# A change to a kernel

A Trainium2 kernel in raw Bass. Each change is traced through the code before it is run; then its result is given, and at the end why.

## The inputs

From the reference program:

~~~python
kernel_name = 'mk_dlrm_tower_d1_rec_r8_57a5f0'
~~~

The reference program's inputs, by name, type and shape:

~~~text
dense_ctx: float32 [1024, 16]
ids: int32 [1024, 16]
tbl_0: float32 [1250, 256]
tbl_1: float32 [1250, 256]
tbl_2: float32 [1250, 256]
tbl_3: float32 [12500, 256]
tbl_4: float32 [12500, 256]
tbl_5: float32 [1000, 256]
tbl_6: float32 [12500, 256]
tbl_7: float32 [1250, 256]
tbl_8: float32 [12500, 256]
tbl_9: float32 [12500, 256]
tbl_10: float32 [1250, 256]
tbl_11: float32 [1250, 256]
tbl_12: float32 [12500, 256]
tbl_13: float32 [1250, 256]
tbl_14: float32 [12500, 256]
tbl_15: float32 [1250, 256]
W_top1: float32 [64, 512]
b_top1: float32 [512]
W_top2: float32 [512, 256]
b_top2: float32 [256]
W_top3: float32 [256, 1]
L0_rec_Ws: float32 [3, 16, 256]
L0_rec_bs: float32 [3, 16]
~~~

## The kernel

This version passes the check below.

~~~python
import concourse.bass as bass
from concourse import mybir
from contextlib import ExitStack
def dlrm_tower(nc, dense_ctx, ids, tables, W_top1, b_top1, W_top2, b_top2, W_top3, layer_W, layer_b, out):
    fp32 = mybir.dt.float32
    i32 = mybir.dt.int32
    ALU = mybir.AluOpType
    ACT = mybir.ActivationFunctionType
    AX = mybir.AxisListType
    B, F = ids.shape
    L, O, E = layer_W.shape
    T = B // 128
    H = E // 128
    HB = H * 128
    D = dense_ctx.shape[1]
    C1 = W_top1.shape[1] // 128
    C2 = W_top2.shape[1] // 128
    KIN = L * O + D
    G8 = 128 // O
    NP = F // 2
    POOL_ROWS = [(0, 1, 15), (1, 2, 14), (12, 13, 3)]
    VEC_FIELDS = [14, 13, 11, 10, 9, 8, 7, 6, 5, 4, 3, 2]
    QUAD = 4
    RING_1 = 44
    RING = 44
    vec_segments = []
    at = 0
    for f in VEC_FIELDS:
        g, left = f + 1, F - 1 - f
        while left:
            n = min(left, RING_1 - at) if at < RING_1 else left
            vec_segments.append((f, g, n, at if at < RING_1 else at - RING_1, at))
            g, left, at = g + n, left - n, at + n
    VEC_PAIRS = at
    POOL_PAIRS = sum(n for _, _, n in POOL_ROWS)
    assert VEC_PAIRS + POOL_PAIRS == F * (F - 1) // 2 and VEC_PAIRS - RING_1 == RING
    NV = len(vec_segments)
    NPOOL = len(POOL_ROWS)
    VQ, PQ = VEC_PAIRS // QUAD, POOL_PAIRS // QUAD
    V0, V1, DIAG, PROJ, V2, P0, V3, P1, V4, V5 = range(10)
    USES = 10
    SETS = {V0: [("v", q) for q in range(0, 4)], V1: [("v", q) for q in range(4, 8)],
            DIAG: [("d", q) for q in range(4)], V2: [("v", q) for q in range(8, 12)],
            P0: [("p", q) for q in range(0, 4)], V3: [("v", q) for q in range(12, 16)],
            P1: [("p", q) for q in range(4, PQ)], V4: [("v", q) for q in range(16, 20)],
            V5: [("v", q) for q in range(20, VQ)]}
    ORDER = sorted(SETS)
    NS = len(ORDER)
    RELUED = 5
    SQUARES = 2
    FPS = F // SQUARES
    OPERANDS = [7, 6, 5, 4, 3, 2, 1]
    NOP = len(OPERANDS)
    def set_pairs(u):
        return QUAD * len(SETS[u]) // 4
    def operand_at(m, p):
        return (m + NOP * p) % 2
    def last_segment(f_list):
        return max(i for i, s in enumerate(vec_segments) if s[0] in f_list)
    freed_after = [last_segment([f for f in VEC_FIELDS if f // 2 == n]) + 1 for n in OPERANDS]
    def segments_before_quad(q):
        need = QUAD * (q + 1)
        return min(i for i, s in enumerate(vec_segments) if s[4] + s[2] >= need) + 1
    def pool_rows_before_quad(q):
        total = 0
        for i, (_, _, n) in enumerate(POOL_ROWS):
            total += n
            if total >= QUAD * (q + 1):
                return i + 1
    def ring_guard(seg):
        _, _, n, slot, number = seg
        first_turn = number < RING_1
        readers = []
        for u, quads in SETS.items():
            for kind, q in quads:
                if kind != "v":
                    continue
                for s in range(QUAD * q, QUAD * q + QUAD):
                    turn1 = s < RING_1
                    if turn1 != first_turn and slot <= (s if turn1 else s - RING_1) < slot + n:
                        readers.append(u)
        return (1 if first_turn else 0), max(readers) if readers else None
    CH = 4
    OC = O // CH
    def count(per_tile, t, n):
        return per_tile * (t + 2) + n
    ctx = ExitStack()
    with ctx:
        def sb(name, shape, dt=fp32):
            return ctx.enter_context(nc.sbuf_tensor(name, shape, dt))
        def ps(name, shape):
            return ctx.enter_context(nc.psum_tensor(name, shape, fp32))
        def sem(name):
            return ctx.enter_context(nc.semaphore(name))
        ids_sb = sb("ids_sb", [128, 2, F], i32)
        X = [sb(f"X{p}", [128, F, E]) for p in range(2)]
        XT = [sb(f"XT{p}", [128, F, HB]) for p in range(2)]
        vec_pairs = sb("vec_pairs", [128, RING, HB])
        pool_pairs = sb("pool_pairs", [128, POOL_PAIRS, HB])
        squares = sb("squares", [128, F, HB])
        relued = sb("relued", [128, RELUED, 512])
        partial = sb("partial", [128, 4, 128])
        proj = sb("proj", [128, 4, 128])
        cross = sb("cross", [128, O, F * F])
        mlp_in = [sb(f"mlp_in{p}", [128, KIN]) for p in range(2)]
        mlp_inT = sb("mlp_inT", [KIN, 128])
        hidden1 = sb("hidden1", [128, C1, 128])
        hidden2 = sb("hidden2", [128, C2, 128])
        tick_word = sb("tick_word", [1, 1])
        y_row = sb("y_row", [1, 2, 128])
        ident = sb("ident", [128, 128])
        pick_in_32 = sb("pick_in_32", [128, 32])
        spread32 = sb("spread32", [O, 4, 32])
        layer_rows = sb("layer_rows", [L * O, E])
        bias_in = sb("bias_in", [O, 1])
        WT = sb("WT", [128, H, 64])
        bias0 = sb("bias0", [128, 2])
        bias12 = sb("bias12", [128, 2 * O])
        w1 = sb("w1", [KIN, C1, 128])
        w2 = sb("w2", [128, C1, C2 * 128])
        w3 = sb("w3", [128, C2])
        b1 = sb("b1", [128, C1])
        b2 = sb("b2", [128, C2])
        turn_bank = ps("turn_bank", [128, 512])
        operand_bank = [ps(f"operand_bank{i}", [128, 512]) for i in range(2)]
        work_bank = [ps(f"work_bank{i}", [128, 512]) for i in range(2)]
        sum_bank = ps("sum_bank", [128, 512])
        proj_bank = ps("proj_bank", [128, 512])
        misc_bank = ps("misc_bank", [128, 512])
        z0_ps = misc_bank[:, 0:O]
        mlp_inT_ps = misc_bank[0:KIN, 128:256]
        ids_in = [sem(f"ids_in{p}") for p in range(2)]
        dense_in = [sem(f"dense_in{p}") for p in range(2)]
        y_out = [sem(f"y_out{p}") for p in range(2)]
        gathered = [sem(f"gathered{f}") for f in range(F)]
        weights_in = sem("weights_in")
        mlp_weights_in = sem("mlp_weights_in")
        tick = sem("tick")
        const_pool = sem("const_pool")
        const_vec = sem("const_vec")
        setup_vec = sem("setup_vec")
        setup_pe = sem("setup_pe")
        setup_act = sem("setup_act")
        turned = sem("turned")
        xt_ready = sem("xt_ready")
        operand_ready = sem("operand_ready")
        vec_done = sem("vec_done")
        pool_done = sem("pool_done")
        squared = sem("squared")
        work_filled = sem("work_filled")
        work_drained = sem("work_drained")
        set_summed = sem("set_summed")
        sums_copied = sem("sums_copied")
        z0_ready = sem("z0_ready")
        z0_kept = sem("z0_kept")
        proj_ready = sem("proj_ready")
        crossed = sem("crossed")
        cross_summed = sem("cross_summed")
        mlp_pe = sem("mlp_pe")
        mlp_act = sem("mlp_act")
        MA = C1 + C2 + 2
        block = ctx.enter_context(nc.Block())
        def steps(step):
            step(0, 0, 0, True, True, False)
            with nc_loop[0](0, (T - 2) // 2) as i:
                step(2 * i + 1, 1, i, True, True, True)
                step(2 * i + 2, 0, i, True, True, True)
            step(T - 1, 1, (T - 2) // 2, True, False, True)
            step(T, 0, (T - 2) // 2, False, False, True)
        nc_loop = [None]
        @block.sync
        def _(sp):
            def fetch_ids(t, p, first):
                if not first:
                    sp.wait_ge(turned, NP * (t - 1))
                sp.dma_start(ids_sb[:, p, :], ids[bass.ds(t * 128, 128), :]).then_inc(ids_in[p], 16)
            def fetch_dense(t, p, first):
                if not first:
                    sp.wait_ge(mlp_pe, count(4, t - 2, 1))
                sp.dma_start(mlp_in[p][:, L * O:KIN],
                             dense_ctx[bass.ds(t * 128, 128), :]).then_inc(dense_in[p], 16)
            def store(t, p):
                sp.wait_ge(mlp_act, count(MA, t, MA))
                sp.dma_start(out[bass.ds(t * 128, 128), :].rearrange("b o -> o b"),
                             y_row[0:1, p, :]).then_inc(y_out[p], 16)
            fetch_ids(0, 0, True)
            for p in range(2):
                sp.nop().then_inc(y_out[p], 16)
            fetch_ids(1, 1, True)
            sp.dma_start(layer_rows[:, :], layer_W.rearrange("l o e -> (l o) e")).then_inc(weights_in, 16)
            sp.dma_start(bias12[:, :], layer_b.rearrange("l o -> (l o)")[None, O:L * O]
                         .to_broadcast([128, 2 * O])).then_inc(weights_in, 16)
            with nc.allow_non_contiguous_dma(reason="16 biases, once"):
                sp.dma_start(bias_in[:, :], layer_b[0:1, :].rearrange("l o -> o l")).then_inc(weights_in, 16)
            fetch_dense(0, 0, True)
            fetch_dense(1, 1, True)
            sp.dma_start(w1[:, :, :], W_top1.rearrange("k (c n) -> k c n", n=128)).then_inc(mlp_weights_in, 16)
            sp.dma_start(w2[:, :, :], W_top2.rearrange("(c k) n -> k c n", k=128)).then_inc(mlp_weights_in, 16)
            with nc.allow_non_contiguous_dma(reason="768 biases and 256 weights, once"):
                sp.dma_start(w3[:, :], W_top3.rearrange("(c k) o -> k (c o)", k=128)).then_inc(mlp_weights_in, 16)
                sp.dma_start(b1[:, :], b_top1.rearrange("(c k) -> k c", k=128)).then_inc(mlp_weights_in, 16)
                sp.dma_start(b2[:, :], b_top2.rearrange("(c k) -> k c", k=128)).then_inc(mlp_weights_in, 16)
            with sp.Fori(0, (T - 2) // 2) as i:
                fetch_ids(2 * i + 2, 0, False)
                fetch_ids(2 * i + 3, 1, False)
                fetch_dense(2 * i + 2, 0, False)
                store(2 * i, 0)
                fetch_dense(2 * i + 3, 1, False)
                store(2 * i + 1, 1)
            store(T - 2, 0)
            store(T - 1, 1)
            for p in range(2):
                sp.wait_ge(y_out[p], 16 * (T // 2 + 1))
        @block.gpsimd
        def _(pool):
            def take_waits(n):
                pool.wait_ge(const_pool, 2)
                if not (isinstance(n, int) and n == 0):
                    pool.wait_ge(tick, n)
                pool.tensor_tensor(tick_word[:, :], ident[0:1, 0:1], ident[0:1, 0:1], ALU.mult).then_inc(tick, 1)
            def gathers(t, p, k):
                first = isinstance(k, int) and k == 0
                pool.wait_ge(ids_in[p], 16 * (k + 1))
                if not first:
                    for f in range(F):
                        pool.wait_ge(gathered[f], 16 * t)
                    pool.wait_ge(turned, NP * (t - 1))
                    pool.wait_ge(operand_ready, NOP * (t - 2) + NOP // 2 + 1)
                    take_waits(2 * (t - 2))
                elif t == 1:
                    for f in range(F):
                        pool.wait_ge(gathered[f], 16)
                for f in reversed(range(F)):
                    if f == F // 2 - 1 and not first:
                        pool.wait_ge(operand_ready, NOP * (t - 1))
                        take_waits(2 * (t - 2) + 1)
                    pool.indirect_dma_start(
                        X[p][:, f, :], None, tables[f][:, :],
                        bass.IndirectOffsetOnAxis(ap=ids_sb[:, p, f:f + 1], axis=0)).then_inc(gathered[f], 16)
            def pairs(t, p):
                at = 0
                pool.wait_ge(xt_ready, NP * (t + 1))
                if not (isinstance(t, int) and t == 0):
                    pool.wait_ge(work_filled, USES * t)
                for f, g, n in POOL_ROWS:
                    pool.tensor_tensor(pool_pairs[:, at:at + n, :],
                                       XT[p][:, f:f + 1, :].to_broadcast([128, n, HB]),
                                       XT[p][:, g:g + n, :], ALU.mult).then_inc(pool_done, 1)
                    at += n
            pool.memset(ident[:, :], 0.0).then_inc(const_pool, 1)
            gathers(0, 0, 0)
            pool.wait_ge(const_pool, 1)
            pool.affine_select(out=ident[:, :], in_=ident[:, :], compare_op=ALU.not_equal, fill=1.0,
                               base=0, pattern=[[-1, 128]], channel_multiplier=1).then_inc(const_pool, 1)
            gathers(1, 1, 0)
            pairs(0, 0)
            with pool.Fori(0, (T - 2) // 2) as i:
                gathers(2 * i + 2, 0, i + 1)
                pairs(2 * i + 1, 1)
                gathers(2 * i + 3, 1, i + 1)
                pairs(2 * i + 2, 0)
            pairs(T - 1, 1)
        @block.scalar
        def _(act):
            def turn_copy(t, p, n, first=False):
                m = NP - 1 - n
                act.wait_ge(turned, NP * t + m + 1)
                if m == 0 and not first:
                    act.wait_ge(vec_done, NV * (t - 1))
                    act.wait_ge(pool_done, NPOOL * (t - 1))
                    act.wait_ge(squared, SQUARES * (t - 1))
                    act.wait_ge(work_filled, USES * (t - 2) + PROJ + 1)
                act.activation(XT[p][:, 2 * n:2 * n + 2, :], turn_bank[:, :], ACT.Copy).then_inc(xt_ready, 1)
            def square(t, p, i, first):
                if i == 0:
                    act.wait_ge(xt_ready, NP * (t + 1))
                    if not first:
                        act.wait_ge(work_filled, USES * (t - 1) + DIAG + 1)
                act.activation(squares[:, i * FPS:(i + 1) * FPS, :], XT[p][:, i * FPS:(i + 1) * FPS, :],
                               ACT.Square).then_inc(squared, 1)
            def relu_set(t, u, first):
                s = ORDER.index(u)
                act.wait_ge(work_filled, USES * t + u + 1)
                if s >= RELUED:
                    act.wait_ge(set_summed, NS * t + s - RELUED + 1)
                elif not first:
                    act.wait_ge(set_summed, NS * t)
                cols = 128 * set_pairs(u)
                twice = u != DIAG
                act.activation(relued[:, s % RELUED, 0:cols], work_bank[u % 2][:, 0:cols], ACT.Relu,
                               bias=bias0[:, 1:2] if twice else bias0[:, 0:1],
                               scale=2.0 if twice else 1.0).then_inc(work_drained, 1)
            def copy_sums(t):
                act.wait_ge(set_summed, NS * (t + 1))
                act.activation(partial[:, :, :], sum_bank[:, :], ACT.Copy).then_inc(sums_copied, 1)
            def copy_proj(t, first):
                act.wait_ge(work_filled, USES * t + PROJ + 1)
                if not first:
                    act.wait_ge(proj_ready, t)
                act.activation(proj[:, :, :], work_bank[PROJ % 2][:, :], ACT.Copy).then_inc(work_drained, 1)
            def sum_cross(t, p, l, c):
                act.wait_ge(crossed, count(2 * CH, t, CH * l + c + 1))
                for o in range(OC * c, OC * c + OC):
                    last = act.activation(cross[:, o, :], cross[:, o, :], ACT.Relu,
                                          bias=bias12[:, O * l + o:O * l + o + 1],
                                          accum_out=mlp_in[p][:, O * (l + 1) + o:O * (l + 1) + o + 1])
                last.then_inc(cross_summed, 1)
            def mlp(t, p, k, part):
                act.wait_ge(mlp_pe, count(4, t, part + 1))
                if part == 0:
                    act.activation(mlp_inT[:, :], mlp_inT_ps, ACT.Copy).then_inc(mlp_act, 1)
                elif part == 1:
                    for c in range(C1):
                        act.activation(hidden1[:, c, :], turn_bank[:, c * 128:(c + 1) * 128], ACT.Relu,
                                       bias=b1[:, c:c + 1]).then_inc(mlp_act, 1)
                elif part == 2:
                    for c in range(C2):
                        act.activation(hidden2[:, c, :], turn_bank[:, c * 128:(c + 1) * 128], ACT.Relu,
                                       bias=b2[:, c:c + 1]).then_inc(mlp_act, 1)
                else:
                    act.wait_ge(y_out[p], 16 * (k + 1))
                    act.activation(y_row[0:1, p, :], turn_bank[0:1, 256:384], ACT.Copy).then_inc(mlp_act, 1)
            def step(t, p, k, front, fetch, back):
                first = isinstance(t, int) and t == 0
                q = 1 - p
                if back:
                    copy_sums(t - 1)
                if front:
                    square(t, p, 0, first)
                if back:
                    sum_cross(t - 1, q, 0, 0)
                    sum_cross(t - 1, q, 0, 1)
                if front:
                    relu_set(t, V0, first)
                if fetch:
                    turn_copy(t + 1, q, 7, first)
                if back:
                    sum_cross(t - 1, q, 0, 2)
                    sum_cross(t - 1, q, 0, 3)
                if fetch:
                    turn_copy(t + 1, q, 6)
                if front:
                    relu_set(t, V1, first)
                    square(t, p, 1, first)
                    relu_set(t, DIAG, first)
                    copy_proj(t, first)
                if fetch:
                    turn_copy(t + 1, q, 5)
                    turn_copy(t + 1, q, 4)
                if back:
                    sum_cross(t - 1, q, 1, 0)
                    sum_cross(t - 1, q, 1, 1)
                if front:
                    relu_set(t, V2, first)
                if fetch:
                    turn_copy(t + 1, q, 3)
                if back:
                    sum_cross(t - 1, q, 1, 2)
                if front:
                    relu_set(t, P0, first)
                if fetch:
                    turn_copy(t + 1, q, 2)
                if back:
                    sum_cross(t - 1, q, 1, 3)
                if fetch:
                    turn_copy(t + 1, q, 1)
                if front:
                    relu_set(t, V3, first)
                if fetch:
                    turn_copy(t + 1, q, 0)
                if front:
                    relu_set(t, P1, first)
                if back:
                    mlp(t - 1, q, k, 0)
                    mlp(t - 1, q, k, 1)
                if front:
                    relu_set(t, V4, first)
                if back:
                    mlp(t - 1, q, k, 2)
                if front:
                    relu_set(t, V5, first)
                if back:
                    mlp(t - 1, q, k, 3)
            act.wait_ge(setup_pe, 1)
            act.wait_ge(const_vec, 1)
            for h in range(H):
                act.activation(WT[:, h, 0:O], work_bank[0][:, 48 * h:48 * h + O], ACT.Copy).then_inc(setup_act, 1)
                act.activation(WT[:, h, 2 * O:4 * O], work_bank[0][:, 48 * h + O:48 * h + 3 * O],
                               ACT.Copy).then_inc(setup_act, 1)
            for i in range(2):
                act.activation(bias0[:, i:i + 1], work_bank[0][:, 128:129], ACT.Copy,
                               scale=1.0 + i).then_inc(setup_act, 1)
            act.wait_ge(setup_act, 6)
            act.wait_ge(mlp_weights_in, 80)
            act.nop().then_inc(cross_summed, 2 * 2 * CH)
            act.nop().then_inc(mlp_act, 2 * MA)
            for n in reversed(range(NP)):
                turn_copy(0, 0, n, True)
            nc_loop[0] = act.Fori
            steps(step)
        @block.tensor
        def _(pe):
            def turn(t, p, n, first=False):
                m = NP - 1 - n
                for f in (2 * n + 1, 2 * n):
                    pe.wait_ge(gathered[f], 16 * (t + 1))
                if not (first and m == 0):
                    pe.wait_ge(xt_ready, NP * t + m)
                if m == 0 and not first:
                    pe.wait_ge(mlp_act, count(MA, t - 3, MA))
                for i in range(2):
                    for h in range(H):
                        last = pe.transpose(turn_bank[:, 256 * i + 128 * h:256 * i + 128 * h + 128],
                                            X[p][:, 2 * n + i, 128 * h:128 * h + 128], ident[:, :])
                last.then_inc(turned, 1)
            def operand(t, p, m, first=False):
                n = OPERANDS[m]
                if m >= 2:
                    pe.wait_ge(vec_done, NV * t + freed_after[m - 2])
                elif not first:
                    pe.wait_ge(vec_done, NV * (t - 1) + freed_after[NOP - 2 + m])
                for f in (2 * n, 2 * n + 1):
                    pe.wait_ge(gathered[f], 16 * (t + 1))
                for i in range(2):
                    for h in range(H):
                        last = pe.transpose(
                            operand_bank[operand_at(m, p)][:, 256 * i + 128 * h:256 * i + 128 * h + 128],
                            X[p][:, 2 * n + i, 128 * h:128 * h + 128], ident[:, :])
                last.then_inc(operand_ready, 1)
            def wait_work_bank(t, u, first):
                if not (first and u < 2):
                    pe.wait_ge(work_drained, USES * t + u - 1)
            def contract(t, u, first):
                wait_work_bank(t, u, first)
                for kind in ("v", "p", "d"):
                    quads = [q for k, q in SETS[u] if k == kind]
                    if quads and kind == "v":
                        pe.wait_ge(vec_done, NV * t + segments_before_quad(quads[-1]))
                    elif quads and kind == "p":
                        pe.wait_ge(pool_done, NPOOL * t + pool_rows_before_quad(quads[-1]))
                    elif quads:
                        pe.wait_ge(squared, SQUARES * (t + 1))
                for h in range(H):
                    n = set_pairs(u)
                    for j in range(4):
                        kind, q = SETS[u][n * j // QUAD]
                        slot = QUAD * q + n * j % QUAD
                        if kind == "v" and slot >= RING_1:
                            slot -= RING_1
                        src = {"v": vec_pairs, "p": pool_pairs, "d": squares}[kind]
                        last = pe.matmul(work_bank[u % 2][32 * j:32 * j + 32, 0:128 * n], WT[:, h, 0:32],
                                         src[:, slot:slot + n, 128 * h:128 * h + 128],
                                         start=(h == 0), stop=(h == H - 1))
                last.then_inc(work_filled, 1)
            def add_sets(t, uses, first):
                s = ORDER.index(uses[-1])
                pe.wait_ge(work_drained, USES * t + uses[-1] + 1)
                if uses[0] == ORDER[0] and not first:
                    pe.wait_ge(sums_copied, t)
                for u in uses:
                    s = ORDER.index(u)
                    j = s % 4
                    cols = 128 * set_pairs(u)
                    pe.matmul(sum_bank[32 * j:32 * j + 32, 0:cols], pick_in_32[:, :], relued[:, s % RELUED, 0:cols],
                              start=(s < 4), stop=(s + 4 >= NS)).then_inc(set_summed, 1)
            def project(t, p, first):
                wait_work_bank(t, PROJ, first)
                for h in range(H):
                    for j in range(4):
                        last = pe.matmul(work_bank[PROJ % 2][32 * j:32 * j + 32, :], WT[:, h, 32:64],
                                         XT[p][:, 4 * j:4 * j + 4, 128 * h:128 * h + 128],
                                         start=(h == 0), stop=(h == H - 1))
                last.then_inc(work_filled, 1)
            def turn_proj(t):
                pe.wait_ge(work_drained, USES * t + PROJ + 1)
                pe.wait_ge(crossed, count(2 * CH, t - 1, 2 * CH))
                for i in range(4):
                    last = pe.transpose(proj_bank[:, 128 * i:128 * i + 128], proj[:, i, :], ident[:, :])
                last.then_inc(proj_ready, 1)
            def finish_z0(t):
                pe.wait_ge(sums_copied, t + 1)
                pe.wait_ge(z0_kept, count(1, t - 1, 1))
                for k in range(4):
                    last = pe.matmul(z0_ps, partial[:, k, :], pick_in_32[:, 0:O], start=(k == 0), stop=(k == 3))
                last.then_inc(z0_ready, 1)
            def mlp(t, p, k, part):
                if part == 0:
                    pe.wait_ge(cross_summed, count(2 * CH, t, 2 * CH))
                    pe.wait_ge(z0_kept, count(1, t, 1))
                    pe.wait_ge(dense_in[p], 16 * (k + 1))
                    pe.matmul(mlp_inT_ps, mlp_in[p][:, :], ident[:, :], start=True, stop=True).then_inc(mlp_pe, 1)
                elif part == 1:
                    pe.wait_ge(mlp_act, count(MA, t, 1))
                    pe.wait_ge(xt_ready, NP * T if isinstance(t, int) and t >= T - 2 else NP * (t + 3))
                    for c in range(C1):
                        last = pe.matmul(turn_bank[:, c * 128:(c + 1) * 128], w1[:, c, :], mlp_inT[:, :],
                                         start=True, stop=True)
                    last.then_inc(mlp_pe, 1)
                elif part == 2:
                    pe.wait_ge(mlp_act, count(MA, t, 1 + C1))
                    for m in range(C2):
                        for c in range(C1):
                            last = pe.matmul(turn_bank[:, m * 128:(m + 1) * 128], w2[:, c, m * 128:(m + 1) * 128],
                                             hidden1[:, c, :], start=(c == 0), stop=(c == C1 - 1))
                    last.then_inc(mlp_pe, 1)
                else:
                    pe.wait_ge(mlp_act, count(MA, t, 1 + C1 + C2))
                    for m in range(C2):
                        last = pe.matmul(turn_bank[0:1, 256:384], w3[:, m:m + 1], hidden2[:, m, :],
                                         start=(m == 0), stop=(m == C2 - 1))
                    last.then_inc(mlp_pe, 1)
            def step(t, p, k, front, fetch, back):
                first = isinstance(t, int) and t == 0
                q = 1 - p
                if front and not first:
                    operand(t, p, 2)
                    operand(t, p, 3)
                if back:
                    finish_z0(t - 1)
                if front:
                    if not first:
                        operand(t, p, 4)
                    contract(t, V0, first)
                if fetch:
                    turn(t + 1, q, 7)
                if front and not first:
                    operand(t, p, 5)
                if fetch:
                    turn(t + 1, q, 6)
                if front:
                    contract(t, V1, first)
                    contract(t, DIAG, first)
                    project(t, p, first)
                if fetch:
                    turn(t + 1, q, 5)
                if front:
                    operand(t, p, 6)
                if fetch:
                    turn(t + 1, q, 4)
                if front:
                    contract(t, V2, first)
                if fetch:
                    turn(t + 1, q, 3)
                if front:
                    add_sets(t, (V0, V1, DIAG, V2), first)
                    contract(t, P0, first)
                if fetch:
                    turn(t + 1, q, 2)
                if front:
                    turn_proj(t)
                if fetch:
                    turn(t + 1, q, 1)
                if front:
                    contract(t, V3, first)
                if fetch:
                    turn(t + 1, q, 0)
                    operand(t + 1, q, 0)
                if front:
                    contract(t, P1, first)
                if back:
                    mlp(t - 1, q, k, 0)
                    mlp(t - 1, q, k, 1)
                if front:
                    contract(t, V4, first)
                if fetch:
                    operand(t + 1, q, 1)
                if back:
                    mlp(t - 1, q, k, 2)
                if front:
                    contract(t, V5, first)
                    add_sets(t, (P0, V3, P1, V4), first)
                if back:
                    mlp(t - 1, q, k, 3)
                if front:
                    add_sets(t, (V5,), first)
            pe.wait_ge(const_pool, 2)
            pe.wait_ge(const_vec, 1)
            pe.wait_ge(weights_in, 48)
            for h in range(H):
                pe.transpose(work_bank[0][:, 48 * h:48 * h + 48], layer_rows[:, 128 * h:128 * h + 128],
                             ident[0:L * O, 0:L * O])
            pe.matmul(work_bank[0][:, 128:129], spread32[:, :, :], bias_in[:, :], start=True,
                      stop=True).then_inc(setup_pe, 1)
            pe.nop().then_inc(mlp_pe, 2 * 4)
            pe.wait_ge(setup_act, 6)
            for m, n in enumerate(reversed(range(NP))):
                turn(0, 0, n, True)
                if m < 6:
                    operand(0, 0, m, True)
            pe.wait_ge(mlp_weights_in, 80)
            nc_loop[0] = pe.Fori
            steps(step)
        @block.vector
        def _(vec):
            def segments(t, p, fields, first):
                for i, seg in enumerate(vec_segments):
                    f, g, n, slot, _ = seg
                    if f not in fields:
                        continue
                    m = OPERANDS.index(f // 2)
                    vec.wait_ge(operand_ready, NOP * t + m + 1)
                    vec.wait_ge(xt_ready, NP * t + NP - (g // 2))
                    back, use = ring_guard(seg)
                    if use is not None and not (first and back):
                        vec.wait_ge(work_filled, USES * (t - back) + use + 1)
                    col = 256 * (f % 2)
                    vec.tensor_tensor(vec_pairs[:, slot:slot + n, :],
                                      operand_bank[operand_at(m, p)][:, None, col:col + HB].to_broadcast([128, n, HB]),
                                      XT[p][:, g:g + n, :], ALU.mult).then_inc(vec_done, 1)
            def keep_z0(t, p):
                vec.wait_ge(z0_ready, t + 1)
                vec.wait_ge(mlp_pe, count(4, t - 2, 1))
                vec.tensor_copy(mlp_in[p][:, 0:O], z0_ps).then_inc(z0_kept, 1)
            def cross_products(t, p, l):
                if l == 0:
                    vec.wait_ge(z0_kept, count(1, t, 1))
                    vec.wait_ge(proj_ready, t + 1)
                    vec.wait_ge(cross_summed, count(2 * CH, t - 1, 2 * CH))
                else:
                    vec.wait_ge(cross_summed, count(2 * CH, t, CH))
                z = mlp_in[p][:, None, O * l:O * l + O, None].to_broadcast([128, OC, O, F])
                P = proj_bank[:, :].rearrange("p (x l o) -> p l o x", l=2, o=O)
                for c in range(CH):
                    vec.tensor_tensor(cross[:, OC * c:OC * c + OC, :].rearrange("p o (g x) -> p o g x", x=F),
                                      z, P[:, l, OC * c:OC * c + OC, None, :].to_broadcast([128, OC, O, F]),
                                      ALU.mult).then_inc(crossed, 1)
            def step(t, p, k, front, fetch, back):
                first = isinstance(t, int) and t == 0
                if front:
                    segments(t, p, (14, 13, 11, 10, 9), first)
                if back:
                    keep_z0(t - 1, 1 - p)
                    cross_products(t - 1, 1 - p, 0)
                if front:
                    segments(t, p, (8, 7, 6), first)
                if back:
                    cross_products(t - 1, 1 - p, 1)
                if front:
                    segments(t, p, (5, 4, 3, 2), first)
            vec.memset(WT[:, :, :], 0.0).then_inc(setup_vec, 1)
            vec.wait_ge(const_pool, 2)
            vec.tensor_reduce(pick_in_32[:, :], ident[:, :].rearrange("p (j c) -> p c j", c=32),
                              AX.X, ALU.add).then_inc(setup_vec, 1)
            vec.tensor_copy(spread32[:, :, :], ident[0:O, None, 0:32].to_broadcast([O, 4, 32])).then_inc(setup_vec, 1)
            vec.wait_ge(setup_vec, 3)
            vec.nop().then_inc(const_vec, 1)
            vec.nop().then_inc(z0_kept, 2)
            vec.nop().then_inc(crossed, 2 * 2 * CH)
            nc_loop[0] = vec.Fori
            steps(step)
_TABLES = [f"tbl_{f}" for f in range(16)]
_INS = ["dense_ctx", "ids"] + _TABLES + ["W_top1", "b_top1", "W_top2", "b_top2", "W_top3", "L0_rec_Ws", "L0_rec_bs"]
_OUTS = [((1024, 1), "float32")]
def kernel(**inputs):
    import numpy as _np
    import concourse.bacc as _bacc
    from concourse import mybir as _mybir
    from concourse.bass_utils import run_bass_kernel_spmd as _run
    nc = _bacc.Bacc("TRN2", target_bir_lowering=False, num_devices=1)
    arrays, args = {}, {}
    for name in _INS:
        a = _np.ascontiguousarray(inputs[name])
        arrays[f"in_{name}"] = a
        args[name] = nc.dram_tensor(f"in_{name}", a.shape, _mybir.dt.from_np(a.dtype), kind="ExternalInput").ap()
    shape, dtype = _OUTS[0]
    y = nc.dram_tensor("out_y", shape, _mybir.dt.from_np(_np.dtype(dtype)), kind="ExternalOutput").ap()
    dlrm_tower(nc, args["dense_ctx"], args["ids"], [args[n] for n in _TABLES], args["W_top1"], args["b_top1"],
               args["W_top2"], args["b_top2"], args["W_top3"], args["L0_rec_Ws"], args["L0_rec_bs"], y)
    r = _run(nc, [arrays], core_ids=[0])
    return r.results[0]["out_y"]
~~~

## The check

Each version is built for the chip and then run in the instruction-level simulator with its race detector on. The run must end, and the outputs must be finite and agree with the reference within bounds. A version can fail by a data race, a semaphore race, a deadlock, NaN or inf, wrong values, a read of memory that it has not written, or a refusal by the build. The simulator fills memory that was never written with NaN and refuses most reads of bytes that still belong to an earlier tile. The race detector takes semaphore waits and drains, with what follows from them, as order. Queue order serves between TensorE's matmuls and transposes, except in the row-tile case below; on another engine it does not order a compute instruction's write after an earlier compute instruction's read, whatever the distance. It also counts as data races, when nothing orders them, two engines on one PSUM bank and 32-partition quadrant, reads included; two matmuls from different row tiles of one tiling mode into one bank and quadrant; and two Pool instructions in which different Q7 cores both read or both write the same 16 partitions, the cores being counted from each operand's start partition. A wait on an engine's compute instruction covers its earlier compute instructions. Most reads of SBUF or PSUM bytes last written under another tensor's name are refused, padding included.

## Change 1, to the kernel above

~~~diff
--- before.py
+++ after.py
@@ -18,8 +18,8 @@
     KIN = L * O + D
     G8 = 128 // O
     NP = F // 2
-    POOL_ROWS = [(0, 1, 15), (1, 2, 14), (12, 13, 3)]
-    VEC_FIELDS = [14, 13, 11, 10, 9, 8, 7, 6, 5, 4, 3, 2]
+    POOL_ROWS = [(0, 1, 15), (4, 5, 11), (12, 13, 3), (13, 14, 2), (14, 15, 1)]
+    VEC_FIELDS = [11, 10, 9, 8, 7, 6, 5, 3, 2, 1]
     QUAD = 4
     RING_1 = 44
     RING = 44
@@ -37,24 +37,22 @@
     NV = len(vec_segments)
     NPOOL = len(POOL_ROWS)
     VQ, PQ = VEC_PAIRS // QUAD, POOL_PAIRS // QUAD
-    V0, V1, DIAG, PROJ, V2, P0, V3, P1, V4, V5 = range(10)
+    DIAG, V0, PROJ, P0, V1, P1, V2, V3, V4, V5 = range(10)
     USES = 10
-    SETS = {V0: [("v", q) for q in range(0, 4)], V1: [("v", q) for q in range(4, 8)],
-            DIAG: [("d", q) for q in range(4)], V2: [("v", q) for q in range(8, 12)],
-            P0: [("p", q) for q in range(0, 4)], V3: [("v", q) for q in range(12, 16)],
-            P1: [("p", q) for q in range(4, PQ)], V4: [("v", q) for q in range(16, 20)],
+    SETS = {DIAG: [("d", q) for q in range(4)], V0: [("v", q) for q in range(0, 4)],
+            P0: [("p", q) for q in range(0, 4)], V1: [("v", q) for q in range(4, 8)],
+            P1: [("p", q) for q in range(4, PQ)], V2: [("v", q) for q in range(8, 12)],
+            V3: [("v", q) for q in range(12, 16)], V4: [("v", q) for q in range(16, 20)],
             V5: [("v", q) for q in range(20, VQ)]}
     ORDER = sorted(SETS)
     NS = len(ORDER)
     RELUED = 5
     SQUARES = 2
     FPS = F // SQUARES
-    OPERANDS = [7, 6, 5, 4, 3, 2, 1]
+    OPERANDS = [5, 4, 3, 2, 1, 0]
     NOP = len(OPERANDS)
     def set_pairs(u):
         return QUAD * len(SETS[u]) // 4
-    def operand_at(m, p):
-        return (m + NOP * p) % 2
     def last_segment(f_list):
         return max(i for i, s in enumerate(vec_segments) if s[0] in f_list)
     freed_after = [last_segment([f for f in VEC_FIELDS if f // 2 == n]) + 1 for n in OPERANDS]
@@ -179,13 +177,7 @@
                     sp.wait_ge(mlp_pe, count(4, t - 2, 1))
                 sp.dma_start(mlp_in[p][:, L * O:KIN],
                              dense_ctx[bass.ds(t * 128, 128), :]).then_inc(dense_in[p], 16)
-            def store(t, p):
-                sp.wait_ge(mlp_act, count(MA, t, MA))
-                sp.dma_start(out[bass.ds(t * 128, 128), :].rearrange("b o -> o b"),
-                             y_row[0:1, p, :]).then_inc(y_out[p], 16)
             fetch_ids(0, 0, True)
-            for p in range(2):
-                sp.nop().then_inc(y_out[p], 16)
             fetch_ids(1, 1, True)
             sp.dma_start(layer_rows[:, :], layer_W.rearrange("l o e -> (l o) e")).then_inc(weights_in, 16)
             sp.dma_start(bias12[:, :], layer_b.rearrange("l o -> (l o)")[None, O:L * O]
@@ -200,17 +192,15 @@
                 sp.dma_start(w3[:, :], W_top3.rearrange("(c k) o -> k (c o)", k=128)).then_inc(mlp_weights_in, 16)
                 sp.dma_start(b1[:, :], b_top1.rearrange("(c k) -> k c", k=128)).then_inc(mlp_weights_in, 16)
                 sp.dma_start(b2[:, :], b_top2.rearrange("(c k) -> k c", k=128)).then_inc(mlp_weights_in, 16)
-            with sp.Fori(0, (T - 2) // 2) as i:
-                fetch_ids(2 * i + 2, 0, False)
-                fetch_ids(2 * i + 3, 1, False)
+            fetch_ids(2, 0, False)
+            fetch_ids(3, 1, False)
+            with sp.Fori(0, (T - 4) // 2) as i:
                 fetch_dense(2 * i + 2, 0, False)
-                store(2 * i, 0)
+                fetch_ids(2 * i + 4, 0, False)
                 fetch_dense(2 * i + 3, 1, False)
-                store(2 * i + 1, 1)
-            store(T - 2, 0)
-            store(T - 1, 1)
-            for p in range(2):
-                sp.wait_ge(y_out[p], 16 * (T // 2 + 1))
+                fetch_ids(2 * i + 5, 1, False)
+            fetch_dense(T - 2, 0, False)
+            fetch_dense(T - 1, 1, False)
         @block.gpsimd
         def _(pool):
             def take_waits(n):
@@ -225,7 +215,7 @@
                     for f in range(F):
                         pool.wait_ge(gathered[f], 16 * t)
                     pool.wait_ge(turned, NP * (t - 1))
-                    pool.wait_ge(operand_ready, NOP * (t - 2) + NOP // 2 + 1)
+                    pool.wait_ge(operand_ready, NOP * (t - 2) + OPERANDS.index(F // 4) + 1)
                     take_waits(2 * (t - 2))
                 elif t == 1:
                     for f in range(F):
@@ -320,67 +310,67 @@
                 else:
                     act.wait_ge(y_out[p], 16 * (k + 1))
                     act.activation(y_row[0:1, p, :], turn_bank[0:1, 256:384], ACT.Copy).then_inc(mlp_act, 1)
+                    act.wait_ge(mlp_act, count(MA, t, MA))
+                    act.dma_start(out[bass.ds(t * 128, 128), :].rearrange("b o -> o b"),
+                                  y_row[0:1, p, :]).then_inc(y_out[p], 16)
             def step(t, p, k, front, fetch, back):
                 first = isinstance(t, int) and t == 0
                 q = 1 - p
                 if back:
                     copy_sums(t - 1)
                 if front:
-                    square(t, p, 0, first)
+                    relu_set(t, DIAG, first)
                 if back:
                     sum_cross(t - 1, q, 0, 0)
                     sum_cross(t - 1, q, 0, 1)
                 if front:
                     relu_set(t, V0, first)
-                if fetch:
-                    turn_copy(t + 1, q, 7, first)
                 if back:
                     sum_cross(t - 1, q, 0, 2)
                     sum_cross(t - 1, q, 0, 3)
                 if fetch:
+                    turn_copy(t + 1, q, 7, first)
                     turn_copy(t + 1, q, 6)
                 if front:
+                    copy_proj(t, first)
+                if fetch:
+                    turn_copy(t + 1, q, 5)
+                if front:
+                    relu_set(t, P0, first)
                     relu_set(t, V1, first)
-                    square(t, p, 1, first)
-                    relu_set(t, DIAG, first)
-                    copy_proj(t, first)
-                if fetch:
-                    turn_copy(t + 1, q, 5)
+                if fetch:
                     turn_copy(t + 1, q, 4)
+                if front:
+                    relu_set(t, P1, first)
+                    relu_set(t, V2, first)
                 if back:
                     sum_cross(t - 1, q, 1, 0)
                     sum_cross(t - 1, q, 1, 1)
-                if front:
-                    relu_set(t, V2, first)
                 if fetch:
                     turn_copy(t + 1, q, 3)
+                    turn_copy(t + 1, q, 2)
                 if back:
                     sum_cross(t - 1, q, 1, 2)
-                if front:
-                    relu_set(t, P0, first)
-                if fetch:
-                    turn_copy(t + 1, q, 2)
-                if back:
                     sum_cross(t - 1, q, 1, 3)
                 if fetch:
                     turn_copy(t + 1, q, 1)
-                if front:
-                    relu_set(t, V3, first)
-                if fetch:
                     turn_copy(t + 1, q, 0)
-                if front:
-                    relu_set(t, P1, first)
                 if back:
                     mlp(t - 1, q, k, 0)
                     mlp(t - 1, q, k, 1)
+                if fetch:
+                    square(t + 1, q, 0, False)
+                if back:
+                    mlp(t - 1, q, k, 2)
+                if front:
+                    relu_set(t, V3, first)
+                if fetch:
+                    square(t + 1, q, 1, False)
+                if back:
+                    mlp(t - 1, q, k, 3)
                 if front:
                     relu_set(t, V4, first)
-                if back:
-                    mlp(t - 1, q, k, 2)
-                if front:
                     relu_set(t, V5, first)
-                if back:
-                    mlp(t - 1, q, k, 3)
             act.wait_ge(setup_pe, 1)
             act.wait_ge(const_vec, 1)
             for h in range(H):
@@ -394,8 +384,12 @@
             act.wait_ge(mlp_weights_in, 80)
             act.nop().then_inc(cross_summed, 2 * 2 * CH)
             act.nop().then_inc(mlp_act, 2 * MA)
+            for p in range(2):
+                act.nop().then_inc(y_out[p], 16)
             for n in reversed(range(NP)):
                 turn_copy(0, 0, n, True)
+            for i in range(SQUARES):
+                square(0, 0, i, True)
             nc_loop[0] = act.Fori
             steps(step)
         @block.tensor
@@ -424,7 +418,7 @@
                 for i in range(2):
                     for h in range(H):
                         last = pe.transpose(
-                            operand_bank[operand_at(m, p)][:, 256 * i + 128 * h:256 * i + 128 * h + 128],
+                            operand_bank[m % 2][:, 256 * i + 128 * h:256 * i + 128 * h + 128],
                             X[p][:, 2 * n + i, 128 * h:128 * h + 128], ident[:, :])
                 last.then_inc(operand_ready, 1)
             def wait_work_bank(t, u, first):
@@ -512,66 +506,59 @@
             def step(t, p, k, front, fetch, back):
                 first = isinstance(t, int) and t == 0
                 q = 1 - p
+                if back:
+                    finish_z0(t - 1)
                 if front and not first:
                     operand(t, p, 2)
+                if front:
+                    contract(t, DIAG, first)
+                    contract(t, V0, first)
+                if front and not first:
                     operand(t, p, 3)
-                if back:
-                    finish_z0(t - 1)
-                if front:
-                    if not first:
-                        operand(t, p, 4)
-                    contract(t, V0, first)
                 if fetch:
                     turn(t + 1, q, 7)
-                if front and not first:
+                if front:
+                    project(t, p, first)
+                if fetch:
+                    turn(t + 1, q, 6)
+                    turn(t + 1, q, 5)
+                if front:
+                    operand(t, p, 4)
+                    contract(t, P0, first)
+                    contract(t, V1, first)
+                if fetch:
+                    turn(t + 1, q, 4)
+                if front:
+                    add_sets(t, (DIAG, V0, P0, V1), first)
+                    contract(t, P1, first)
                     operand(t, p, 5)
-                if fetch:
-                    turn(t + 1, q, 6)
-                if front:
-                    contract(t, V1, first)
-                    contract(t, DIAG, first)
-                    project(t, p, first)
-                if fetch:
-                    turn(t + 1, q, 5)
-                if front:
-                    operand(t, p, 6)
-                if fetch:
-                    turn(t + 1, q, 4)
-                if front:
                     contract(t, V2, first)
                 if fetch:
                     turn(t + 1, q, 3)
-                if front:
-                    add_sets(t, (V0, V1, DIAG, V2), first)
-                    contract(t, P0, first)
-                if fetch:
                     turn(t + 1, q, 2)
                 if front:
                     turn_proj(t)
                 if fetch:
                     turn(t + 1, q, 1)
-                if front:
-                    contract(t, V3, first)
-                if fetch:
                     turn(t + 1, q, 0)
-                    operand(t + 1, q, 0)
-                if front:
-                    contract(t, P1, first)
                 if back:
                     mlp(t - 1, q, k, 0)
                     mlp(t - 1, q, k, 1)
+                if fetch:
+                    operand(t + 1, q, 0)
+                if back:
+                    mlp(t - 1, q, k, 2)
+                if front:
+                    contract(t, V3, first)
+                if back:
+                    mlp(t - 1, q, k, 3)
                 if front:
                     contract(t, V4, first)
                 if fetch:
                     operand(t + 1, q, 1)
-                if back:
-                    mlp(t - 1, q, k, 2)
                 if front:
                     contract(t, V5, first)
-                    add_sets(t, (P0, V3, P1, V4), first)
-                if back:
-                    mlp(t - 1, q, k, 3)
-                if front:
+                    add_sets(t, (P1, V2, V3, V4), first)
                     add_sets(t, (V5,), first)
             pe.wait_ge(const_pool, 2)
             pe.wait_ge(const_vec, 1)
@@ -583,10 +570,10 @@
                       stop=True).then_inc(setup_pe, 1)
             pe.nop().then_inc(mlp_pe, 2 * 4)
             pe.wait_ge(setup_act, 6)
-            for m, n in enumerate(reversed(range(NP))):
+            for n in reversed(range(NP)):
                 turn(0, 0, n, True)
-                if m < 6:
-                    operand(0, 0, m, True)
+                if n in OPERANDS[0:4]:
+                    operand(0, 0, OPERANDS.index(n), True)
             pe.wait_ge(mlp_weights_in, 80)
             nc_loop[0] = pe.Fori
             steps(step)
@@ -605,7 +592,7 @@
                         vec.wait_ge(work_filled, USES * (t - back) + use + 1)
                     col = 256 * (f % 2)
                     vec.tensor_tensor(vec_pairs[:, slot:slot + n, :],
-                                      operand_bank[operand_at(m, p)][:, None, col:col + HB].to_broadcast([128, n, HB]),
+                                      operand_bank[m % 2][:, None, col:col + HB].to_broadcast([128, n, HB]),
                                       XT[p][:, g:g + n, :], ALU.mult).then_inc(vec_done, 1)
             def keep_z0(t, p):
                 vec.wait_ge(z0_ready, t + 1)
@@ -627,16 +614,16 @@
             def step(t, p, k, front, fetch, back):
                 first = isinstance(t, int) and t == 0
                 if front:
-                    segments(t, p, (14, 13, 11, 10, 9), first)
+                    segments(t, p, (11, 10, 9, 8), first)
                 if back:
                     keep_z0(t - 1, 1 - p)
                     cross_products(t - 1, 1 - p, 0)
                 if front:
-                    segments(t, p, (8, 7, 6), first)
+                    segments(t, p, (7, 6, 5), first)
                 if back:
                     cross_products(t - 1, 1 - p, 1)
                 if front:
-                    segments(t, p, (5, 4, 3, 2), first)
+                    segments(t, p, (3, 2, 1), first)
             vec.memset(WT[:, :, :], 0.0).then_inc(setup_vec, 1)
             vec.wait_ge(const_pool, 2)
             vec.tensor_reduce(pick_in_32[:, :], ident[:, :].rearrange("p (j c) -> p c j", c=32),
~~~

### Trace

1. Hunks in order.
- `POOL_ROWS`, `VEC_FIELDS`: fields 4, 13, 14 move to Pool and field 1 to Vector. Touches `pool_pairs`, `vec_segments`, NV, NPOOL.
- Use numbers: DIAG=0, V0=1, PROJ=2, P0=3, V1=4, P1=5, V2=6, V3=7, V4=8, V5=9. `OPERANDS` has 6 entries and the bank is `m % 2`.
- Sync: `store`, the `y_out` pre-increments and the closing `y_out` waits are removed. `fetch_ids` and `fetch_dense` are reordered.
- Pool: the first `operand_ready` wait in `gathers` changes.
- Scalar: the output DMA moves into `mlp` part 3, `step` is reordered, `y_out` nops are added, squares run a tile early.
- Tensor: operand bank, `step` order, prologue.
- Vector: operand bank, field groups.

2. Counts. Pool pairs: 15+11+3+2+1 = 32, so PQ=8 and NPOOL=5. Vector pairs: 4+5+6+7+8+9+10+12+13+14 = 88, which gives 120 in total and 88−44 = RING, so the assert holds. Segments: f11 slots 0-3, f10 4-8, f9 9-14, f8 15-21, f7 22-29, f6 30-38, f5 39-43, then on the second turn f5 0-4, f3 5-16, f2 17-29, f1 30-43. NV=11 and `freed_after` = [2,4,6,8,10,11]. Sets need segments V0 4, V1 6, V2 8, V3 10, V4 11, V5 11; Pool rows P0 2, P1 5. Guards inside a tile: second f5 part on V1, f3 on V1, f2 on V1, f1 on V2. First-turn guards reach back to V3 (f11 to f9), V4 (f8, f7), V5 (f6, f5). Buffer sizes are unchanged.

3. Do the uses come in numeric order? TensorE issues DIAG, V0, `project`, P0, V1, P1, V2, V3, V4, V5, which is 0 to 9. ScalarE drains in the same order, with `copy_proj` third, so `work_drained >= USES*t+u-1` names use u−2 on the same bank. `relued` slot reuse: V2 (s=5) waits `set_summed >= NS*t+1`, given by `add_sets(DIAG,V0,P0,V1)`, issued before P1. V4 (s=7) needs 3 and V5 (s=8) needs 4, both from that call. In `sum_bank`, V5 with 256 columns adds onto quadrant 0 after DIAG (start) and P1, all 512 columns having been written first.

4. Operand banks. NOP=6 is even, so `m % 2` alternates across tiles. `operand(t+1,q,0)` waits `vec_done >= 11t+10` (f2, last reader of m=4) and `operand(t+1,q,1)` waits 11t+11 (f1, m=5). In the prologue, n=5,4,3,2 give m=0..3 in order. m=2 waits `vec_done >= 2`: f11 needs `xt_ready >= 2` and f10 needs 3, both already turned. m=3 waits 4: f9 and f8 need `xt_ready` 3 and 4 and operand 2. Step 0 supplies m=4 and 5.

5. Gathers overwriting `X[p]`. `OPERANDS.index(4)` = 1, so the wait is `6(t-2)+2`, covering n=5,4, fields 8 to 11. Fields 12 to 15 are read only by `turn`, covered by `turned >= NP*(t-1)`. Fields 0 to 7 wait `NOP*(t-1)`, all six operands.

6. Is there a cycle in the new order? Step t, TensorE:
- `finish_z0(t-1)` needs `copy_sums(t-1)`, ScalarE's first item.
- `operand 2` needs f10, and `contract V0` needs f8. Those four segments open the Vector step and wait on V3/V4 of t−1 and operands 0, 1, all from step t−1.
- `turn(t+1,7)` needs `gathers(t+1)`, which needs operands of t−1 and precedes `pairs(t)` on Pool. `pairs(t)` waits `work_filled >= 10t`, from step t−1.
- ScalarE `sum_cross(t-1,0,*)` needs `keep_z0` and `proj_ready`, both given earlier.
- `operand 4` needs f6; f7 and f6 need operand 3 of the count, given by m=2. `operand 5` needs segment 8, guarded on V1, already issued. V2 needs the same.
- `turn(t+1,3)` needs `turn_copy 4`, which comes before `relu P1`. `turn 2` needs `turn_copy 3`, behind `sum_cross(1,0..1)`, which needs `cross_products(l=1)`, following f5 on Vector.
- `operand(t+1,0)` needs f2, guarded on V1 only. V4 needs f1, guarded on V2 and operand 5.
- `mlp` part 2 and 3, V3, V4: ScalarE order is mlp0, mlp1, square, mlp2, V3, square, mlp3, V4, V5, compatible with TensorE's mlp2, V3, mlp3, V4.
No wait points forward to something behind it.

7. Sync order. `fetch_dense(t)` waits `mlp_pe >= 4t+1`, part 0 of tile t−2, issued in step t−1. `fetch_ids(t+2)` follows it and feeds `gathers(t+2)`, needed in step t+1. Those gathers precede `pairs(t+1)`, also step t+1. With T=8 the loop runs i=0,1: dense 2 to 5 and ids 4 to 7, then dense 6 and 7. Does `fetch_ids(4)` overwrite ids still read? It waits `turned >= 24`, and turns of tile 2 waited on `gathered` for every field. An `ids_in[0]` increment to 48 follows Pool's wait at 32 through that same chain.

8. Early squares. `square(t+1,q,0)` waits `xt_ready >= 8(t+2)` and `work_filled >= 10t+1`, the DIAG contraction that reads all of `squares`; the second half follows those waits in the queue. Tile 0 is written in the prologue after `xt_ready >= 8`, and DIAG waits `squared >= 2`. `turn_copy(t+1)` at m=0 waits `squared >= 2t`, the squares of tile t−1 on that `XT` buffer, and `work_filled >= 10(t-1)+3` for `project`.

9. `turn_bank`. `mlp` part 1 of t−1 waits `xt_ready >= 8(t+2)`, all copies of tile t+1. For tile 6 the constant 64 applies. The next `turn` m=0 waits `count(MA,t-3,MA)`, the final `y_row` copy. `proj_bank`: `turn_proj(t)` waits for all 8 `crossed` of t−1.

10. Output on ScalarE. The DMA waits `mlp_act >= count(MA,t,MA)`, the copy just issued. `y_out[p]` starts at 16 from a ScalarE nop. Step 1 (tile 0, k=0) waits 16 on parity 0, step 2 (tile 1, k=0) 16 on parity 1, step 3 (k=1) 32, steps 7 and 8 (k=3) 64. Each value past 16 counts the previous store from that `y_row` half, and the next increment is issued only after the wait. ACT is an allowed issuer of plain DMAs per the Trainium skill page "DMA: Bandwidth & Descriptors". The removed lines `sp.wait_ge(y_out[p], 16 * (T // 2 + 1))` leave the stores of tiles 6 and 7 unwaited at the end. No instruction touches `y_row` or those rows of `out` afterwards, so no listed race pair arises; whether the run end drains them, the Trainium skill does not say.

11. Weighing. Counts, bank alternation and use order are consistent, no cycle was found, and every pair of fields is still covered once. The riskiest new access is the ScalarE store of `y_row`: its read is closed by `act.wait_ge(mlp_act, count(MA, t, MA))` and its reuse by `act.wait_ge(y_out[p], 16 * (k + 1))`. The open risk is the two last stores without a completion wait, which is possible rather than certain. The forecast is a pass.

Verdict before the run: it passes the check (chance of passing: 72 in 100).

### Result

The version failed with a semaphore race.

~~~text
SemaphoreRace: The program ends on core 0 but no engine of the core is ordered after these semaphore increments. Wait for each on core 0 before the program ends (a plain Pool drain also waits for Pool's own DMAs):
  semaphore $104 y_out0: Activation (I-1028) (incremented it to 80)
  semaphore $105 y_out1: Activation (I-1091) (incremented it to 80)
~~~

## Trying a fix

Step 10 found the unwaited last stores but dismissed them. `y_out0` (I-1028) and `y_out1` (I-1091) reach 80 through tiles 6 and 7: 16 from the nop plus four stores of 16. No wait asks more than 64, so ScalarE must wait for 80.

~~~diff
--- before.py
+++ after.py
@@ -393,4 +393,6 @@
             nc_loop[0] = act.Fori
             steps(step)
+            for p in range(2):
+                act.wait_ge(y_out[p], 16 * (T // 2 + 1))
         @block.tensor
         def _(pe):
~~~

With T = 8 both waits ask for 80, the full count of each parity, so ScalarE ends after both final stores. Every counted increment is issued earlier on ScalarE, so the waits can be met and no increment follows them. Stores stay on ScalarE as the change intended. The run reached the program's end, which speaks against a deadlock; a wrong value reported only later remains the main risk. Chance of passing: 88 in 100.

The patched version passed the check.

The run confirms that the two closing waits remove the semaphore race and that no other fault shows; the patched version was not run on a chip. The patch cures the fault: the last stores now have a completion wait before the program ends. It gives up no part of the change and holds ScalarE only after its last step. The same waits at the end of the Sync block are another place to mend; no run tested that.

## Why change 1 failed

The message states the deciding rule: before the program ends, some engine of the core must be ordered after each increment it lists. Before the change, Sync's closing waits on both parities met it. The Trainium skill page "DMA: Bandwidth & Descriptors" adds that only the full increment shows that a DMA's data has landed, so without such a wait nothing in the kernel confirms the last 256 rows of `out`.

The trace in hindsight. Step 10 dismissed the two unwaited stores with "No instruction touches `y_row` or those rows of `out` afterwards, so no listed race pair arises". It looked only for pairs of data accesses, although a semaphore race is a fault of its own. Step 11 called the risk "possible rather than certain", but the gap does not depend on timing: on every schedule the last increments of both parities go uncounted.

Step 2 has two miscounts. The guard of f11 (slots 0-3) reaches back to V2, not V3, and the second f5 part (slots 0-4) is guarded on V0, not V1. Step 6 repeats both, with "V3/V4" for the four opening segments and V1 for segment 8. Neither changes the outcome, since each true guard names an earlier use than the one stated.

To carry over. When an output DMA moves to another engine or its closing waits are removed, compare the final value of the semaphore that the DMA increments with the highest wait on it; a last DMA whose increment no engine of the core is ordered after before the program ends fails as a semaphore race. A wait on any engine of the core gives that order, and by the message a plain Pool drain does so for Pool's own DMAs.
